# A change to a kernel

A Trainium2 kernel in raw Bass. Each change is traced through the code before it is run; then its result is given, and at the end why.

## The inputs

The reference program's inputs, by name, type and shape:

~~~text
L0_attn_u: float32 [2, 1024, 128]
L0_attn_in_proj_w: float32 [776, 128]
L0_attn_conv1d_w: float32 [512, 1, 7]
L0_attn_conv1d_b: float32 [512]
L0_attn_dt_bias: float32 [4]
L0_attn_A_log: float32 [4]
L0_attn_D_w: float32 [4, 256]
L0_attn_D_b: float32 [4]
L0_attn_rms_w: float32 [256]
L0_attn_outproj_w: float32 [128, 256]
L0_ffn_ln1_w: float32 [4, 128]
L0_ffn_ln2_w: float32 [4, 128]
L0_ffn_wq: float32 [4, 128, 1024]
L0_ffn_wk: float32 [4, 128, 256]
L0_ffn_wv: float32 [4, 128, 256]
L0_ffn_wo: float32 [4, 1024, 128]
L0_ffn_wr: float32 [4, 128, 8]
L0_ffn_wg: float32 [4, 8, 128, 256]
L0_ffn_wu: float32 [4, 8, 128, 256]
L0_ffn_wd: float32 [4, 8, 256, 128]
~~~

## The kernel

This version passes the check below. Parts that the changes do not touch are left out, as marked.

~~~python
from contextlib import ExitStack
import numpy as np
import concourse.bass as bass
from concourse import mybir
F32 = mybir.dt.float32
F32R = mybir.dt.float32r
BF16 = mybir.dt.bfloat16
U32 = mybir.dt.uint32
ALU = mybir.AluOpType
ACT = mybir.ActivationFunctionType
AX = mybir.AxisListType
P = 128
BATCH, SEQ, DM = 2, 1024, 128
TOK = BATCH * SEQ
NT = TOK // P
TB = SEQ // P
CW = 512
NC4 = TOK // CW
SH, SP, SN = 4, 64, 64
DI = SH * SP
TAPS = 7
PAD = TAPS // 2
RMS_EPS = 1e-5
LAYERS, NH, NKV, HD, FF, NE = 4, 16, 4, 64, 256, 8
REP = NH // NKV
QW = REP * HD
WQKV = 2 * QW + 2 * P
WLAY = 2 + NE + NKV * HD
WEXP = 3 * FF
THETA, EPS = 10000.0, 1e-5
CLIP = 100.0
QT_ORDER = [3, 4, 2, 5, 1, 6, 0, 7]
UNITS = [(b, p, qt, hh) for b in range(BATCH) for p in range(REP // 2) for qt in QT_ORDER for hh in range(2)]
NU = len(UNITS)
NPAIR = NU // 2
CHUNKS = [(u, part) for u in range(NU) for part in range(2 if UNITS[u][2] >= 4 else 1)]
CHUNK_OF = {c: n for n, c in enumerate(CHUNKS)}
NCH = len(CHUNKS)
LAG_N, LAG_T, LAG_PV = 1, 3, 3
R_PROB, R_PT = 5, 4
ROPES = SEQ // CW * 3
PARTS = 2 * ROPES
SIDE = {s: ("b1", k) for k, s in enumerate([1, 3, 5] + list(range(11, 29, 2)))}
SIDE |= {33 + 2 * k: ("b0", k) for k in range(PARTS)}
SIDE |= {57: ("wo", 0), 59: ("wo", 1), 7: ("wo", 2), 9: ("wo", 3)}
SPLIT = 29
LAG_HI, LAG_LO = 2, 3
HEAD = 12
SPLIT_1, SPLIT_0 = 4, 12
def chunk(u, part):
    n = CHUNK_OF.get((u % NU, part))
    return None if n is None else u // NU * NCH + n
def last_chunk(u):
    return chunk(u, 1) or chunk(u, 0)
def buffer_before(u):
    r = u % NU
    if r >= R_PROB:
        return u - R_PROB
    return u - r - 1 - (NU - 1 - r) % R_PROB if u >= NU else None
def side(s, last):
    if s < 0 or s % NU not in SIDE:
        return None
    kind, k = SIDE[s % NU]
    owner = s // NU - (kind == "wo" and k >= 2)
    if owner < 0 or last and (owner == 1 or kind == "b0"):
        return None
    return kind, k, owner
def side_before(s, last):
    while s > 0:
        s -= 1
        if side(s, last):
            return side(s, last)
    return None
ARENA = 20480
GU = NC4 * 2
ITER_GU, ITER_Y = 2 * GU, 2 * NC4
def build(nc, u_tok, u_feat, w_in, conv_w, w_scan_out, rope, w_attn, w_o, w_layer, w_expert, out):
    with ExitStack() as ctx:
        def sb(name, shape, dt=F32):
            return ctx.enter_context(nc.sbuf_tensor(name, shape, dt))
        def sem(name):
            return ctx.enter_context(nc.semaphore(name))
        x = sb("x", [P, NT, DM])
        x1 = sb("x1", [P, NT, DM])
        hT = sb("hT", [P, TOK])
        cos_t = sb("cos_t", [P, SEQ])
        sin_t = sb("sin_t", [P, SEQ])
        wqkv = sb("wqkv", [P, WQKV])
        wqk_hi = sb("wqk_hi", [P, WQKV], F32R)
        wqk_lo = sb("wqk_lo", [P, WQKV], F32R)
        h_hi = sb("h_hi", [P, TOK], F32R)
        h_lo = sb("h_lo", [P, TOK], F32R)
        wo = sb("wo", [P, 2, DM])
        wlay = sb("wlay", [P, WLAY])
# ... lines 95 to 123 left out
        at = [0]
        def cut(*dims, new=False):
            if new:
                at[0] = 0
            n = int(np.prod(dims))
            v = arena[:, at[0]:at[0] + n]
            at[0] += n
            assert at[0] <= ARENA
            if len(dims) == 2:
                v = v.rearrange("p (a b) -> p a b", b=dims[1])
            if len(dims) == 3:
                v = v.rearrange("p (a b c) -> p a b c", b=dims[1], c=dims[2])
            return v
        ra = cut(2, CW, new=True)
        rb = cut(2, CW)
        v_all = cut(NT, NKV * HD)
# ... lines 140 to 147 left out
        SEQP = SEQ + 2 * PAD
# ... lines 149 to 165 left out
        def cut_x1(*dims):
            n = int(np.prod(dims))
            v = x1[:, :, :].rearrange("p t d -> p (t d)")[:, x1_at[0]:x1_at[0] + n]
            x1_at[0] += n
            assert x1_at[0] <= NT * DM
            return v.rearrange("p (a b) -> p a b", b=dims[1]) if len(dims) == 2 else v
# ... lines 172 to 193 left out
        ps_s = ctx.enter_context(nc.psum_tensor("ps_s", [P, 2, 2 * CW], F32))
        ps_t = ctx.enter_context(nc.psum_tensor("ps_t", [P, 2, CW], F32))
        ps_o = ctx.enter_context(nc.psum_tensor("ps_o", [P, 2, CW], F32))
        def bank(i):
            if i < 4:
                return ps_s[:, i // 2, (i % 2) * CW:(i % 2 + 1) * CW]
            return (ps_t if i < 6 else ps_o)[:, i % 2, :]
# ... lines 201 to 206 left out
        s_wl = sem("s_wl")
# ... lines 208 to 242 left out
        s_hh = sem("s_hh")
        s_hl = sem("s_hl")
        s_hn = sem("s_hn")
        s_nt = sem("s_nt")
        s_ht = sem("s_ht")
        s_vn = sem("s_vn")
        s_v = sem("s_v")
        s_ve = sem("s_ve")
        s_vg = sem("s_vg")
        s_qk = sem("s_qk")
        s_rc = sem("s_rc")
        s_rs = sem("s_rs")
        s_hi = sem("s_hi")
        s_lo = sem("s_lo")
        s_s = sem("s_s")
        s_m = sem("s_m")
        s_e = sem("s_e")
        s_r = sem("s_r")
# ... lines 261 to 269 left out
        s_alone = sem("s_alone")
# ... lines 271 to 277 left out
        s_ya = sem("s_ya")
        s_fin = sem("s_fin")
        block = ctx.enter_context(nc.Block())
        def scan_unit(v):
            c, b, d = v // 4, v // 2 % 2, v % 2
            return c, b, d, b * TB + (c if d == 0 else TB - 1 - c)
        NV = 4 * TB
        def c_cols(t, d):
            b, lo = t // TB, t % TB * P
            return c_pad[d * SN:(d + 1) * SN, b, lo + 2 * d:lo + 2 * d + P]
        @block.sync
        def _(sp):
            sp.dma_start(wsm[:, :], w_in).then_inc(s_in, 16)
            sp.dma_start(hT[:, :], u_feat).then_inc(s_in, 16)
            sp.dma_start(wqkv[:, 264:318], conv_w).then_inc(s_in, 16)
            sp.dma_start(wqkv[:, 0:264], w_scan_out).then_inc(s_in, 16)
            sp.dma_start(x[:, :, :], u_tok).then_inc(s_u, 16)
            sp.dma_start(cos_t[:, :], rope[0]).then_inc(s_u, 16)
            sp.dma_start(sin_t[:, :], rope[1]).then_inc(s_u, 16)
            sp.dma_start(wlay[:, :], w_layer[0]).then_inc(s_wl, 16)
            sp.dma_start(wo[:, :, :], w_o[0]).then_inc(s_wo, 16)
            for q in range(2):
                sp.dma_start(wexp[:, q, :], w_expert[q]).then_inc(s_we[q], 16)
            sp.wait_ge(s_x, 1)
            sp.dma_start(wqkv[:, :], w_attn[0]).then_inc(s_wa, 16)
            with sp.Fori(0, LAYERS) as layer:
                with sp.Fori(0, NKV) as g:
# ... lines 305 to 307 left out
                    sp.wait_ge(s_ow, it * NC4 + NC4)
                    sp.dma_start(wo[:, :, :], w_o[it + 1]).then_inc(s_wo, 16)
                sp.wait_ge(s_hh, (layer * 2 + 2) * NC4)
                sp.wait_ge(s_rt, layer + 1)
                sp.dma_start(wlay[:, :], w_layer[layer + 1]).then_inc(s_wl, 16)
                with sp.Fori(0, NE // 2) as e2:
                    it = layer * (NE // 2) + e2
# ... lines 315 to 322 left out
            sp.wait_ge(s_wo, 16 * (LAYERS * NKV + 1))
            sp.wait_ge(s_wl, 16 * (LAYERS + 1))
            for q in range(2):
                sp.wait_ge(s_we[q], 16 * (LAYERS * NE // 2 + 1))
        @block.gpsimd
        def _(pool):
            steps = [0]
            def fill(ap, value):
                steps[0] += 1
                pool.memset(ap, value).then_inc(s_cstep, 1)
                return steps[0]
            def keep(ap, pattern, base, ch, fill_value):
                pool.affine_select(out=ap, in_=ap, compare_op=ALU.is_ge, fill=fill_value, base=base,
                                   pattern=pattern, channel_multiplier=ch).then_inc(s_const, 1)
# ... lines 337 to 346 left out
            fill(c_pad[:, :, SEQ + 1:SEQ + 2], 0.0)
            pool.wait_ge(s_cstep, steps[0])
            for m in (ident, ident_b):
                pool.affine_select(out=m[:, :], in_=m[:, :], compare_op=ALU.not_equal, fill=1.0, base=0,
# ... lines 351 to 358 left out
            pool.iota(iota8[:, :], pattern=[[1, NE]], base=0, channel_multiplier=0,
                      allow_small_or_imprecise_dtypes=True).then_inc(s_const, 1)
            pool.wait_ge(s_coef, 1)
            pool.wait_ge(s_tre, NT)
            for t in range(NT):
                ins = pool.tensor_tensor(
# ... lines 365 to 367 left out
            ins.then_inc(s_yi, 1)
            pool.wait_ge(s_coef, 2)
            for v in range(NV):
                c, b, d, t = scan_unit(v)
                if v >= 2:
                    pool.wait_ge(s_eg, v - 1)
                pool.tensor_tensor(
                    a_u[:, v % 2], tri[:, 2 + d, :].unsqueeze(1).to_broadcast([P, SH, P]),
                    a_dt[:, t, d * SH:(d + 1) * SH].unsqueeze(2).to_broadcast([P, SH, P]), ALU.mult)\
                    .then_inc(s_au, 1)
                if v >= 2:
                    pool.wait_ge(s_y, v - 1)
                pool.tensor_tensor(
                    xw[:, v % 2, :].rearrange("p (h e) -> p h e", h=SH),
# ... lines 382 to 384 left out
            def root(n):
                pool.wait_ge(s_var, n)
                pool.tensor_tensor(rstd[:, :], var[:, :], neg_half[:, :], ALU.pow).then_inc(s_pow, 1)
            root(1)
            root(2)
            pool.wait_ge(s_x, 2)
            pool.tensor_copy(x1[:, :, :], x[:, :, :]).then_inc(s_x1, 1)
            with pool.Fori(0, LAYERS) as layer:
                root(layer * 2 + 3)
                def item(half, i):
                    pool.wait_ge(s_rc, half * PARTS + 2 * i + 2)
                    pool.tensor_tensor(ra[:, i % 2, :], ra[:, i % 2, :], rb[:, i % 2, :], ALU.add)\
                        .then_inc(s_rs, 1)
                def group_v(it, g, b):
                    half = slice(b * TB, (b + 1) * TB)
                    pool.sem_inc(s_alone, 1)
                    pool.tensor_copy(v_g[:, half, :], v_all[:, half, bass.ts(g, HD)]).then_inc(s_vg, 1)
                def group(it, g, last):
                    for i in range(ROPES):
                        item(it * 2 + 1, i)
                    pool.wait_ge(s_pv, it * NPAIR + 1)
                    group_v(it, g, 1)
                    if not last:
                        for i in range(ROPES):
                            item(it * 2 + 2, i)
                            if i == 2:
                                pool.wait_ge(s_pv, it * NPAIR + NPAIR // 2)
                                group_v(it, g + 1, 0)
                pool.wait_ge(s_ve, layer * (NT // 2) + NT // 2)
                group_v(layer * NKV, 0, 0)
                for i in range(ROPES):
                    item(layer * NKV * 2, i)
                with pool.Fori(0, NKV - 1) as g:
                    group(layer * NKV + g, g, False)
                group(layer * NKV + NKV - 1, NKV - 1, True)
                root(layer * 2 + 4)
            root(2 * LAYERS + 3)
        @block.scalar
        def _(act):
            for b in range(BATCH):
# ... lines 425 to 432 left out
                for j in range(4):
                    act.wait_ge(s_conv, b * 4 + j + 1)
                    dst = xbT[:, j, b * SEQ:(b + 1) * SEQ] if j < 3 else c_pad[:, b, 1:SEQ + 1]
                    act.activation(dst, dst, ACT.Silu).then_inc(s_silu, 1)
            for t in range(NT):
                act.wait_ge(s_tr, t + 1)
                act.activation(xb[:, t, :], bank(t % 4)[:, 0:DI + P], ACT.Copy).then_inc(s_tre, 1)
            act.activation(exp_a[:, :], hc[:, 8:16], ACT.Exp).then_inc(s_as, 1)
            act.wait_ge(s_vs, 3)
# ... lines 442 to 473 left out
            def norm_out(n, w):
                for c in range(NC4):
                    act.wait_ge(s_nt, n * NC4 + c + 1)
                    act.activation(hT[:, c * CW:(c + 1) * CW], bank(c), ACT.Copy, scale=wlay[:, w:w + 1])\
                        .then_inc(s_ht, 1)
                    act.activation(h_hi[:, c * CW:(c + 1) * CW], bank(c), ACT.Copy, scale=wlay[:, w:w + 1])\
                        .then_inc(s_hh, 1)
            def qk_high(it):
                act.wait_ge(s_wa, it * 16 + 16)
                act.activation(wqk_hi[:, :], wqkv[:, :], ACT.Copy).then_inc(s_qhi, 1)
            def expert_high(q, loads):
                act.wait_ge(s_we[q], loads * 16)
                act.activation(wg_hi[:, q, :], wexp[:, q, 0:2 * FF], ACT.Copy).then_inc(s_ghi, 1)
            qk_high(0)
            with act.Fori(0, LAYERS) as layer:
                act.wait_ge(s_wl, layer * 16 + 16)
                norm_out(layer * 2, 0)
                for i in range(NT // 2):
                    act.wait_ge(s_v, layer * (NT // 2) + i + 1)
                    act.activation(v_all[:, 2 * i:2 * i + 2, :],
                                   bank(4 + i % 4).rearrange("p (t n) -> p t n", t=2), ACT.Copy)\
                        .then_inc(s_ve, 1)
                def high(b, half, i):
                    c, what = i // 3, i % 3
                    cols = slice(b * SEQ + c * CW, b * SEQ + (c + 1) * CW)
                    act.wait_ge(s_rs, half * ROPES + i + 1)
                    if what == 0:
                        act.activation(k_hi[:, cols], ra[:, i % 2, :], ACT.Copy).then_inc(s_hi, 1)
                    else:
                        h = 2 * (what - 1)
                        act.activation(qs[0:HD, h, cols], ra[0:HD, i % 2, :], ACT.Copy, scale=HD ** -0.5)
                        act.activation(qs[HD:P, h + 1, cols], ra[HD:P, i % 2, :], ACT.Copy,
                                       scale=HD ** -0.5).then_inc(s_hi, 1)
                def steps(it, s0, s1, last=False):
                    for s in range(s0, s1):
                        j2 = s - 1 - LAG_T - LAG_PV
                        if j2 >= 0 and j2 % 2 == 0 and not (last and j2 >= NU):
                            j = j2 // 2
                            b, p, qt, _ = UNITS[j2 % NU]
                            col = (b * TB + qt) * P
                            act.wait_ge(s_pv, it * NPAIR + j + 1)
                            act.activation(o_t[:, p, col:col + P], ps_o[:, 0, j % 4 * P:(j % 4 + 1) * P],
                                           ACT.Copy).then_inc(s_oe, 1)
                        u = s - LAG_T
                        if u >= 0 and not (last and u >= NU):
                            for part in range(2 if chunk(u, 1) else 1):
                                n = chunk(u, part)
                                k0, k1 = part * 4, min(UNITS[u % NU][2] + 1, part * 4 + 4)
                                act.wait_ge(s_t, it * NCH + n + 1)
                                if u >= R_PT:
                                    act.wait_ge(s_pv, it * NPAIR + (u - R_PT) // 2 + 1)
                                act.activation(prob_t[:, u % R_PT, k0:k1, :],
                                               ps_t[:, n % 2, 0:(k1 - k0) * P].rearrange("p (k n) -> p k n", n=P),
                                               ACT.Copy).then_inc(s_ev, 1)
                        if not (last and s >= NU):
                            act.wait_ge(s_m, it * NU + s + 1)
                            if buffer_before(s) is not None:
                                act.wait_ge(s_t, it * NCH + last_chunk(buffer_before(s)) + 1)
                            u = s % NU
                            w = (UNITS[u][2] + 1) * P
                            act.activation(prob[:, u % R_PROB, 0:w], ps_s[:, s % 2, 0:w], ACT.Exp,
                                           bias=negmax[:, u:u + 1], accum_out=rowsum[:, u:u + 1])\
                                .then_inc(s_e, 1)
                        if s == SPLIT:
                            act.wait_ge(s_qk, (it * 2 + 2) * PARTS)
                            qk_high(it + 1)
                        got = side(s - LAG_HI, last)
                        if got and got[0] != "wo" and got[1] % 2 == 1:
                            kind, k, o = got
                            if kind == "b1":
                                high(1, (it + o) * 2 + 1, k // 2)
                            else:
                                high(0, (it + o) * 2 + 2, k // 2)
                for i in range(ROPES):
                    high(0, layer * NKV * 2, i)
                steps(layer * NKV, 0, HEAD)
                with act.Fori(0, NKV - 1) as g:
                    steps(layer * NKV + g, HEAD, NU + HEAD)
                steps(layer * NKV + NKV - 1, HEAD, NU + HEAD, last=True)
                act.wait_ge(s_s, (layer + 1) * NKV * NU)
                expert_high(0, layer * (NE // 2) + 1)
# ... lines 555 to 570 left out
        def _(dve):
            vs = [0]
            def step(ins):
                vs[0] += 1
                ins.then_inc(s_vs, 1)
                dve.wait_ge(s_vs, vs[0])
# ... lines 577 to 579 left out
            for b in range(BATCH):
                for j in range(4):
# ... lines 582 to 585 left out
                    for k in range(1, TAPS):
                        cstep[0] += 1
                        dve.wait_ge(s_vn, cstep[0])
                        ins = dve.scalar_tensor_tensor(out=dst, in0=proj[:, j, k:k + SEQ], scalar=cw[:, j, k:k + 1],
                                                       in1=dst, op0=ALU.mult, op1=ALU.add)
                        ins.then_inc(s_vn if k < TAPS - 1 else s_conv, 1)
            N_CONV = cstep[0]
            dve.wait_ge(s_dd, 1)
# ... lines 594 to 665 left out
            def squares(src, width, chain):
                for t in range(NT):
                    ins = dve.tensor_tensor_reduce(out=sq_for(width, t), in0=src[:, t, :], in1=src[:, t, :], scale=1.0,
                                                   scalar=0.0, op0=ALU.mult, op1=ALU.add,
                                                   accum_out=ssq[:, t:t + 1])
                chain(ins)
                dve.tensor_scalar(var[:, :], ssq[:, :], 1.0 / width, EPS, ALU.mult, ALU.add).then_inc(s_var, 1)
            def sq_for(width, t):
                return hn[:, t, :] if width == DM else flat[:, t * DI:(t + 1) * DI]
# ... lines 675 to 688 left out
            def moments(chain):
                for t in range(NT):
                    chain(dve.bn_stats(bn[:, t % 2, :], x[:, t, :]))
                    ins = dve.bn_aggr(mean_var[:, t, :], bn[:, t % 2, :])
                chain(ins)
                dve.tensor_scalar(var[:, :], mean_var[:, :, 1], EPS, None, ALU.add).then_inc(s_var, 1)
            moments(step)
            dve.wait_ge(s_pow, 2)
# ... lines 697 to 701 left out
            def qk_low(it):
                dve.wait_ge(s_qhi, it + 1)
                dve.tensor_tensor(wqk_lo[:, :], wqkv[:, :], wqk_hi[:, :].bitcast(F32), ALU.subtract)\
                    .then_inc(s_qlo, 1)
            def expert_low(q, n):
                dve.wait_ge(s_ghi, n)
                dve.tensor_tensor(wg_lo[:, q, :], wexp[:, q, 0:2 * FF], wg_hi[:, q, :].bitcast(F32), ALU.subtract)\
                    .then_inc(s_glo, 1)
            def h_low(n):
                for c in range(NC4):
                    cols = slice(c * CW, (c + 1) * CW)
                    dve.wait_ge(s_hh, n * NC4 + c + 1)
                    dve.tensor_tensor(h_lo[:, cols], hT[:, cols], h_hi[:, cols].bitcast(F32), ALU.subtract)\
                        .then_inc(s_hl, 1)
            qk_low(0)
            def norm(n, between=None):
                def chain(ins):
                    ins.then_inc(s_vn, 1)
                    dve.wait_ge(s_vn, N_CONV + n + 1)
                squares(x, DM, chain)
                if between:
                    between()
                dve.wait_ge(s_pow, n + 3)
                for t in range(NT):
                    ins = dve.tensor_scalar(hn[:, t, :], x[:, t, :], rstd[:, t:t + 1], None, ALU.mult)
                    if t % 4 == 3:
                        ins.then_inc(s_hn, 1)
            with dve.Fori(0, LAYERS) as layer:
                norm(layer * 2)
                h_low(layer * 2)
                def multiply(half, k, src):
                    i, c = k // 2, k // 6
                    dve.wait_ge(s_qk, half * PARTS + k + 1)
                    if i >= 2:
                        dve.wait_ge(s_lo, half * ROPES + i - 1)
                    dst, table = ((ra, cos_t), (rb, sin_t))[k % 2]
                    dve.tensor_tensor(dst[:, i % 2, :], src, table[:, c * CW:(c + 1) * CW], ALU.mult)\
                        .then_inc(s_rc, 1)
                def low(b, half, i):
                    c, what = i // 3, i % 3
                    cols = slice(b * SEQ + c * CW, b * SEQ + (c + 1) * CW)
                    dve.wait_ge(s_hi, half * ROPES + i + 1)
                    if what == 0:
                        dve.tensor_tensor(k_lo[:, cols], ra[:, i % 2, :], k_hi[:, cols].bitcast(F32),
                                          ALU.subtract).then_inc(s_lo, 1)
                    else:
                        h = 2 * (what - 1)
                        dve.scalar_tensor_tensor(
                            out=qs[HD:P, h, cols], in0=ra[0:HD, i % 2, :], scalar=HD ** -0.5,
                            in1=qs[0:HD, h, cols].bitcast(F32), op0=ALU.mult, op1=ALU.subtract)
                        dve.scalar_tensor_tensor(
                            out=qs[0:HD, h + 1, cols], in0=ra[HD:P, i % 2, :], scalar=HD ** -0.5,
                            in1=qs[HD:P, h + 1, cols].bitcast(F32), op0=ALU.mult, op1=ALU.subtract)\
                            .then_inc(s_lo, 1)
                def add_heads(it, c, src):
                    dve.wait_ge(s_ow, it * NC4 + c + 1)
                    dve.tensor_tensor(x[:, 4 * c:4 * c + 4, :], src.rearrange("p (t d) -> p t d", t=4),
                                      x[:, 4 * c:4 * c + 4, :], ALU.add).then_inc(s_xa, 1)
                def steps(it, s0, s1, last=False):
                    for s in range(s0, s1):
                        if not (last and s >= NU):
                            u = s % NU
                            w = (UNITS[u][2] + 1) * P
                            dve.wait_ge(s_s, it * NU + s + 1)
                            dve.tensor_reduce(negmax[:, u:u + 1], ps_s[:, s % 2, 0:w], AX.X, ALU.max,
                                              negate=True).then_inc(s_m, 1)
                        u = s - LAG_N
                        if u >= 0 and not (last and u >= NU):
                            dve.wait_ge(s_e, it * NU + u + 1)
                            c = u % NU
                            dve.reciprocal(rrow[:, c:c + 1], rowsum[:, c:c + 1]).then_inc(s_r, 1)
                            dve.wait_ge(s_r, it * NU + u + 1)
                            ap = prob[:, c % R_PROB, 0:(UNITS[c][2] + 1) * P]
                            dve.tensor_scalar(ap, ap, rrow[:, c:c + 1], None, ALU.mult).then_inc(s_p, 1)
                        got = side(s - 1, last)
                        if got:
                            kind, k, o = got
                            if kind == "wo":
                                add_heads(it + o, k, ps_o[:, 1, :])
                            else:
                                multiply((it + o) * 2 + (1 if kind == "b1" else 2), k, ps_o[:, 1, :])
                        got = side(s - LAG_LO, last)
                        if got and got[0] != "wo" and got[1] % 2 == 1:
                            kind, k, o = got
                            if kind == "b1":
                                low(1, (it + o) * 2 + 1, k // 2)
                            else:
                                low(0, (it + o) * 2 + 2, k // 2)
                        if s == SPLIT:
                            qk_low(it + 1)
                half = layer * NKV * 2
                for k in range(PARTS + 2):
                    if k < PARTS:
                        multiply(half, k, bank(k % 4))
                    if k >= 3 and k % 2 == 1:
                        low(0, half, k // 2 - 1)
                steps(layer * NKV, 0, HEAD)
                with dve.Fori(0, NKV - 1) as g:
                    steps(layer * NKV + g, HEAD, NU + HEAD)
                steps(layer * NKV + NKV - 1, HEAD, NU + HEAD, last=True)
                dve.wait_ge(s_xa, (layer + 1) * NKV * NC4)
                xf = x[:, :, :].rearrange("p t d -> p (t d)")
                rv = [0]
                def rstep(ins, alone=False):
                    rv[0] += 1
                    ins.then_inc(s_rv, 1)
                    dve.wait_ge(s_rv, layer * 14 + rv[0])
                    if alone:
                        dve.sem_inc(s_alone, 1)
# ... lines 811 to 814 left out
                dve.wait_ge(s_rt, layer + 1)
                dve.tensor_reduce(r1[:, :], logits, AX.X, ALU.max).then_inc(s_rmax, 1)
                dve.wait_ge(s_rmax, layer + 1)
                rstep(dve.tensor_tensor(pe_[:, :, :], logits, r1[:, :].unsqueeze(2).to_broadcast([P, NT, NE]),
# ... lines 819 to 883 left out
        def _(pe):
# ... lines 885 to 933 left out
            for v in range(NV + 1):
                if v < NV:
# ... lines 936 to 943 left out
                    pe.matmul(bank(2 + v % 2)[:, 0:P], xbT[rows, 2, t * P:(t + 1) * P], c_cols(t, d),
                              start=True, stop=True).then_inc(s_eg, 1)
                if v >= 1:
                    products(v - 1)
# ... lines 948 to 975 left out
            pe.wait_ge(s_x, 1)
            def split_product(dst, w_hi, w_lo, cols):
                pe.matmul(dst, w_hi, h_hi[:, cols], start=True, stop=False)
                pe.matmul(dst, w_hi, h_lo[:, cols], start=False, stop=False)
                return pe.matmul(dst, w_lo, h_hi[:, cols], start=False, stop=True)
            def norm_t(n):
                for c in range(NC4):
                    pe.wait_ge(s_hn, n * NC4 + c + 1)
                    for t4 in range(4):
                        ins = pe.transpose(bank(c)[:, t4 * P:(t4 + 1) * P], hn[:, 4 * c + t4, :], ident[:, :])
                    ins.then_inc(s_nt, 1)
            with pe.Fori(0, LAYERS) as layer:
                norm_t(layer * 2)
                pe.wait_ge(s_wl, layer * 16 + 16)
                for i in range(NT // 2):
                    pe.wait_ge(s_ht, layer * 2 * NC4 + i // 2 + 1)
                    if i >= 4:
                        pe.wait_ge(s_ve, layer * (NT // 2) + i - 3)
                    for k in range(2):
                        t = 2 * i + k
                        ins = pe.matmul(bank(4 + i % 4)[:, k * 256:(k + 1) * 256], hT[:, t * P:(t + 1) * P],
                                        wlay[:, 2 + NE:WLAY], start=True, stop=True)
                    ins.then_inc(s_v, 1)
                def part(k, b, dst):
                    i = k // 2
                    c, what = i // 3, i % 3
                    col = 2 * QW if what == 0 else (what - 1) * P
                    col += k % 2 * (P if what == 0 else QW)
                    split_product(dst, wqk_hi[:, col:col + P], wqk_lo[:, col:col + P],
                                  slice(b * SEQ + c * CW, b * SEQ + (c + 1) * CW)).then_inc(s_qk, 1)
                def heads_out(it, c, dst):
                    for t4 in range(4):
                        t = 4 * c + t4
                        for p in range(2):
                            ins = pe.matmul(dst[:, t4 * P:(t4 + 1) * P], o_t[:, p, t * P:(t + 1) * P],
                                            wo[:, p, :], start=(p == 0), stop=(p == 1))
                    ins.then_inc(s_ow, 1)
                def steps(it, s0, s1, last=False):
                    for s in range(s0, s1):
                        if not (last and s >= NU):
                            b, p, qt, hh = UNITS[s % NU]
                            if s % (NU // 2) == 0:
                                pe.wait_ge(s_lo, (it * 2 + s // (NU // 2)) * ROPES + ROPES)
                            if s >= 2:
                                pe.wait_ge(s_e, it * NU + s - 1)
# ... lines 1021 to 1045 left out
                        if j2 >= 0 and j2 % 2 == 0 and not (last and j2 >= NU):
                            j = j2 // 2
                            b, p, qt, _ = UNITS[j2 % NU]
                            if j % (NPAIR // 2) == 0:
                                pe.wait_ge(s_vg, it * 2 + j // (NPAIR // 2) + 1)
                            pe.wait_ge(s_ev, it * NCH + last_chunk(j2 + 1) + 1)
                            if j >= 1:
# ... lines 1053 to 1058 left out
                                        start=(kt == 0), stop=(kt == qt))
                            ins.then_inc(s_pv, 1)
                        got = side(s, last)
                        if got:
                            kind, k, o = got
                            before = side_before(s, last)
                            if before is None:
                                pe.wait_ge(s_rc, (it * 2 + 1) * PARTS)
                            elif before[0] == "wo":
                                pe.wait_ge(s_xa, (it + before[2]) * NC4 + before[1] + 1)
                            else:
                                pe.wait_ge(s_rc, ((it + before[2]) * 2 + (1 if before[0] == "b1" else 2)) * PARTS
                                           + before[1] + 1)
                            if kind == "b1":
                                part(k, 1, ps_o[:, 1, :])
                            if kind == "b0":
                                if k == 0:
                                    pe.wait_ge(s_qlo, it + o + 2)
                                part(k, 0, ps_o[:, 1, :])
                            if kind == "wo":
                                if k == 0:
                                    pe.wait_ge(s_wo, (it + o) * 16 + 16)
                                if k % 2 == 0:
                                    pe.wait_ge(s_oe, (it + o) * NPAIR + (k // 2 + 1) * NPAIR // 2)
                                heads_out(it + o, k, ps_o[:, 1, :])
                half = layer * NKV * 2
                pe.wait_ge(s_qlo, layer * NKV + 1)
                for k in range(PARTS):
                    if k % (PARTS // 2) == 0:
                        pe.wait_ge(s_hl, layer * 2 * NC4 + k // (PARTS // 2) + 1)
                    if k >= 4:
                        pe.wait_ge(s_rc, half * PARTS + k - 3)
                    part(k, 0, bank(k % 4))
                pe.wait_ge(s_hl, (layer * 2 + 1) * NC4)
                pe.wait_ge(s_ve, layer * (NT // 2) + NT // 2)
                steps(layer * NKV, 0, HEAD)
                with pe.Fori(0, NKV - 1) as g:
                    steps(layer * NKV + g, HEAD, NU + HEAD)
                steps(layer * NKV + NKV - 1, HEAD, NU + HEAD, last=True)
                pe.wait_ge(s_xa, (layer + 1) * NKV * NC4)
                norm_t(layer * 2 + 1)
                for t in range(NT):
                    pe.wait_ge(s_ht, layer * 2 * NC4 + NC4 + t // 4 + 1)
                    ins = pe.matmul(ps_o[:, 0, t * NE:(t + 1) * NE], hT[:, t * P:(t + 1) * P], wlay[:, 2:2 + NE],
                                    start=True, stop=True)
                ins.then_inc(s_rt, 1)
                with pe.Fori(0, NE // 2) as e2:
                    it = layer * (NE // 2) + e2
                    pe.wait_ge(s_rv, layer * 14 + 2)
                    pe.wait_ge(s_hl, (layer * 2 + 2) * NC4)
                    pe.wait_ge(s_glo, layer * (NE + 1) + e2 * 2 + 1)
                    for m in range(ITER_GU + 2):
# ... lines 1111 to 1135 left out
def layouts(a):
    def tokens(v):
        return np.ascontiguousarray(v.reshape(NT, P, DM).transpose(1, 0, 2))
# ... lines 1139 to 1149 left out
    def rows(v):
        return np.broadcast_to(v[None], (P, v.size))
    small = np.concatenate([cw, cb, rms, rows(a["L0_attn_dt_bias"]), rows(a["L0_attn_dt_bias"]),
                            rows(a["L0_attn_A_log"]), rows(a["L0_attn_A_log"]), rows(a["L0_attn_D_b"])], axis=1)
    wout = a["L0_attn_outproj_w"].T.reshape(2, P, DM).transpose(1, 0, 2).reshape(P, -1)
    dw = a["L0_attn_D_w"].T.reshape(2, P, SH).transpose(1, 0, 2).reshape(P, -1)
    scan_out = np.concatenate([wout, dw], axis=1)
    inv = (np.float32(1.0) / np.float32(THETA) ** (np.arange(0, HD, 2, dtype=np.float32) / np.float32(HD)))
    f = np.arange(SEQ, dtype=np.float32)[:, None] * inv.astype(np.float32)
    c, s = np.cos(f).T, np.sin(f).T
    rope = np.stack([np.concatenate([c, c, c, c]), np.concatenate([-s, s, -s, s])]).astype(np.float32)
    half = np.concatenate([np.arange(HD // 2, HD), np.arange(HD // 2)])
    wq = a["L0_ffn_wq"].reshape(LAYERS, DM, NKV, REP, HD)
    wk = a["L0_ffn_wk"].reshape(LAYERS, DM, NKV, 1, HD)
    attn = np.concatenate([wq, wq[..., half], wk, wk, wk[..., half], wk[..., half]], axis=3)
    attn = attn.transpose(0, 2, 1, 3, 4).reshape(LAYERS * NKV, DM, WQKV)
    w_o = a["L0_ffn_wo"].reshape(LAYERS, NKV, 2, P, DM).transpose(0, 1, 3, 2, 4).reshape(LAYERS * NKV, P, 2, DM)
    lay = np.concatenate([a["L0_ffn_ln1_w"][:, :, None], a["L0_ffn_ln2_w"][:, :, None], a["L0_ffn_wr"],
                          a["L0_ffn_wv"]], axis=2)
    wd = a["L0_ffn_wd"].reshape(LAYERS, NE, 2, P, DM).transpose(0, 1, 3, 2, 4).reshape(LAYERS, NE, P, 2 * DM)
    exp = np.concatenate([a["L0_ffn_wg"], a["L0_ffn_wu"], wd], axis=3).reshape(LAYERS * NE, P, -1)
    def ahead(v, n):
        return np.concatenate([v, v[:n]])
# ... lines 1173 to 1176 left out
def kernel(**inputs):
    import concourse.bacc as bacc
    from concourse.bass_utils import run_bass_kernel_spmd
    arrays = {n: np.ascontiguousarray(v) for n, v in layouts({k: np.asarray(v) for k, v in inputs.items()}).items()}
    nc = bacc.Bacc("TRN2", target_bir_lowering=False, num_devices=1)
    aps = {n: nc.dram_tensor(n, v.shape, F32, kind="ExternalInput").ap() for n, v in arrays.items()}
    out = nc.dram_tensor("out", (P, NT, DM), F32, kind="ExternalOutput").ap()
    build(nc, out=out, **aps)
    r = run_bass_kernel_spmd(nc, [arrays], core_ids=[0])
    return r.results[0]["out"].transpose(1, 0, 2).reshape(BATCH, SEQ, DM)
~~~

## The check

Each version is built for the chip and then run in the instruction-level simulator with its race detector on. The run must end, and the outputs must be finite and agree with the reference within bounds. A version can fail by a data race, a semaphore race, a deadlock, NaN or inf, wrong values, a read of memory that it has not written, or a refusal by the build. The simulator fills memory that was never written with NaN and refuses most reads of bytes that still belong to an earlier tile. The race detector takes semaphore waits and drains, with what follows from them, as order. Queue order serves between TensorE's matmuls and transposes, except in the row-tile case below; on another engine it does not order a compute instruction's write after an earlier compute instruction's read, whatever the distance. It also counts as data races, when nothing orders them, two engines on one PSUM bank and 32-partition quadrant, reads included; two matmuls from different row tiles of one tiling mode into one bank and quadrant; and two Pool instructions in which different Q7 cores both read or both write the same 16 partitions, the cores being counted from each operand's start partition. A wait on an engine's compute instruction covers its earlier compute instructions. Most reads of SBUF or PSUM bytes last written under another tensor's name are refused, padding included.

## Change 1, to the kernel above

~~~diff
--- before.py
+++ after.py
@@ -24,7 +24,7 @@
 LAYERS, NH, NKV, HD, FF, NE = 4, 16, 4, 64, 256, 8
 REP = NH // NKV
 QW = REP * HD
-WQKV = 2 * QW + 2 * P
+WQKV = QW + P
 WLAY = 2 + NE + NKV * HD
 WEXP = 3 * FF
 THETA, EPS = 10000.0, 1e-5
@@ -39,12 +39,12 @@
 LAG_N, LAG_T, LAG_PV = 1, 3, 3
 R_PROB, R_PT = 5, 4
 ROPES = SEQ // CW * 3
-PARTS = 2 * ROPES
-SIDE = {s: ("b1", k) for k, s in enumerate([1, 3, 5] + list(range(11, 29, 2)))}
-SIDE |= {33 + 2 * k: ("b0", k) for k in range(PARTS)}
-SIDE |= {57: ("wo", 0), 59: ("wo", 1), 7: ("wo", 2), 9: ("wo", 3)}
-SPLIT = 29
-LAG_HI, LAG_LO = 2, 3
+ROT = HD // 2
+SIDE = {s: ("b1", k) for k, s in enumerate([1, 4, 11, 14, 17, 20])}
+SIDE |= {29 + 3 * k: ("b0", k) for k in range(ROPES)}
+SIDE |= {51: ("wo", 0), 53: ("wo", 1), 7: ("wo", 2), 9: ("wo", 3)}
+SPLIT = 22
+LAG_HI, LAG_LO = 5, 6
 HEAD = 12
 SPLIT_1, SPLIT_0 = 4, 12
 def chunk(u, part):
@@ -65,6 +65,8 @@
     if owner < 0 or last and (owner == 1 or kind == "b0"):
         return None
     return kind, k, owner
+def half_of(it, item):
+    return (it + item[2]) * 2 + (1 if item[0] == "b1" else 2)
 def side_before(s, last):
     while s > 0:
         s -= 1
@@ -85,6 +87,7 @@
         hT = sb("hT", [P, TOK])
         cos_t = sb("cos_t", [P, SEQ])
         sin_t = sb("sin_t", [P, SEQ])
+        q_sb = sb("q_sb", [P, 2, CW])
         wqkv = sb("wqkv", [P, WQKV])
         wqk_hi = sb("wqk_hi", [P, WQKV], F32R)
         wqk_lo = sb("wqk_lo", [P, WQKV], F32R)
@@ -251,6 +254,8 @@
         s_vg = sem("s_vg")
         s_qk = sem("s_qk")
         s_rc = sem("s_rc")
+        s_qc = sem("s_qc")
+        s_rp = sem("s_rp")
         s_rs = sem("s_rs")
         s_hi = sem("s_hi")
         s_lo = sem("s_lo")
@@ -281,6 +286,10 @@
         def scan_unit(v):
             c, b, d = v // 4, v // 2 % 2, v % 2
             return c, b, d, b * TB + (c if d == 0 else TB - 1 - c)
+        def rotated(engine, i, n, src):
+            c, m = i // 3, n ^ 1
+            to, fr = slice(n * ROT, (n + 1) * ROT), slice(m * ROT, (m + 1) * ROT)
+            return engine.tensor_tensor(rb[to, i % 2, :], src[fr, :], sin_t[fr, c * CW:(c + 1) * CW], ALU.mult)
         NV = 4 * TB
         def c_cols(t, d):
             b, lo = t // TB, t % TB * P
@@ -391,8 +400,13 @@
             pool.tensor_copy(x1[:, :, :], x[:, :, :]).then_inc(s_x1, 1)
             with pool.Fori(0, LAYERS) as layer:
                 root(layer * 2 + 3)
-                def item(half, i):
-                    pool.wait_ge(s_rc, half * PARTS + 2 * i + 2)
+                def item(half, i, shared=False):
+                    pool.wait_ge(s_qc, half * ROPES + i + 1)
+                    for n in range(2 if shared else 4):
+                        ins = rotated(pool, i, n, q_sb[:, i % 2, :])
+                    ins.then_inc(s_rp, 1)
+                    pool.wait_ge(s_rp, half * ROPES + i + 1)
+                    pool.wait_ge(s_rc, half * ROPES + i + 1)
                     pool.tensor_tensor(ra[:, i % 2, :], ra[:, i % 2, :], rb[:, i % 2, :], ALU.add)\
                         .then_inc(s_rs, 1)
                 def group_v(it, g, b):
@@ -410,10 +424,10 @@
                             if i == 2:
                                 pool.wait_ge(s_pv, it * NPAIR + NPAIR // 2)
                                 group_v(it, g + 1, 0)
+                for i in range(ROPES):
+                    item(layer * NKV * 2, i, shared=True)
                 pool.wait_ge(s_ve, layer * (NT // 2) + NT // 2)
                 group_v(layer * NKV, 0, 0)
-                for i in range(ROPES):
-                    item(layer * NKV * 2, i)
                 with pool.Fori(0, NKV - 1) as g:
                     group(layer * NKV + g, g, False)
                 group(layer * NKV + NKV - 1, NKV - 1, True)
@@ -488,11 +502,11 @@
             with act.Fori(0, LAYERS) as layer:
                 act.wait_ge(s_wl, layer * 16 + 16)
                 norm_out(layer * 2, 0)
-                for i in range(NT // 2):
-                    act.wait_ge(s_v, layer * (NT // 2) + i + 1)
-                    act.activation(v_all[:, 2 * i:2 * i + 2, :],
-                                   bank(4 + i % 4).rearrange("p (t n) -> p t n", t=2), ACT.Copy)\
-                        .then_inc(s_ve, 1)
+                def copy_q(half, i, src):
+                    act.wait_ge(s_qk, half * ROPES + i + 1)
+                    if i >= 2:
+                        act.wait_ge(s_rs, half * ROPES + i - 1)
+                    act.activation(q_sb[:, i % 2, :], src, ACT.Copy).then_inc(s_qc, 1)
                 def high(b, half, i):
                     c, what = i // 3, i % 3
                     cols = slice(b * SEQ + c * CW, b * SEQ + (c + 1) * CW)
@@ -535,17 +549,23 @@
                                            bias=negmax[:, u:u + 1], accum_out=rowsum[:, u:u + 1])\
                                 .then_inc(s_e, 1)
                         if s == SPLIT:
-                            act.wait_ge(s_qk, (it * 2 + 2) * PARTS)
+                            act.wait_ge(s_qk, (it * 2 + 2) * ROPES)
                             qk_high(it + 1)
+                        got = side(s - 1, last)
+                        if got and got[0] != "wo":
+                            copy_q(half_of(it, got), got[1], ps_o[:, 1, :])
                         got = side(s - LAG_HI, last)
-                        if got and got[0] != "wo" and got[1] % 2 == 1:
-                            kind, k, o = got
-                            if kind == "b1":
-                                high(1, (it + o) * 2 + 1, k // 2)
-                            else:
-                                high(0, (it + o) * 2 + 2, k // 2)
-                for i in range(ROPES):
-                    high(0, layer * NKV * 2, i)
+                        if got and got[0] != "wo":
+                            high(got[0] == "b1", half_of(it, got), got[1])
+                for i in range(NT // 2):
+                    if i < ROPES:
+                        copy_q(layer * NKV * 2, i, bank(i % 4))
+                    if i >= 1 and i - 1 < ROPES:
+                        high(0, layer * NKV * 2, i - 1)
+                    act.wait_ge(s_v, layer * (NT // 2) + i + 1)
+                    act.activation(v_all[:, 2 * i:2 * i + 2, :],
+                                   bank(4 + i % 4).rearrange("p (t n) -> p t n", t=2), ACT.Copy)\
+                        .then_inc(s_ve, 1)
                 steps(layer * NKV, 0, HEAD)
                 with act.Fori(0, NKV - 1) as g:
                     steps(layer * NKV + g, HEAD, NU + HEAD)
@@ -729,14 +749,16 @@
             with dve.Fori(0, LAYERS) as layer:
                 norm(layer * 2)
                 h_low(layer * 2)
-                def multiply(half, k, src):
-                    i, c = k // 2, k // 6
-                    dve.wait_ge(s_qk, half * PARTS + k + 1)
+                def multiply(half, i, src, shared=False):
+                    c = i // 3
+                    dve.wait_ge(s_qk, half * ROPES + i + 1)
                     if i >= 2:
                         dve.wait_ge(s_lo, half * ROPES + i - 1)
-                    dst, table = ((ra, cos_t), (rb, sin_t))[k % 2]
-                    dve.tensor_tensor(dst[:, i % 2, :], src, table[:, c * CW:(c + 1) * CW], ALU.mult)\
-                        .then_inc(s_rc, 1)
+                    ins = dve.tensor_tensor(ra[:, i % 2, :], src, cos_t[:, c * CW:(c + 1) * CW], ALU.mult)
+                    if shared:
+                        for n in range(2, 4):
+                            ins = rotated(dve, i, n, src)
+                    ins.then_inc(s_rc, 1)
                 def low(b, half, i):
                     c, what = i // 3, i % 3
                     cols = slice(b * SEQ + c * CW, b * SEQ + (c + 1) * CW)
@@ -779,22 +801,17 @@
                             if kind == "wo":
                                 add_heads(it + o, k, ps_o[:, 1, :])
                             else:
-                                multiply((it + o) * 2 + (1 if kind == "b1" else 2), k, ps_o[:, 1, :])
+                                multiply(half_of(it, got), k, ps_o[:, 1, :])
                         got = side(s - LAG_LO, last)
-                        if got and got[0] != "wo" and got[1] % 2 == 1:
-                            kind, k, o = got
-                            if kind == "b1":
-                                low(1, (it + o) * 2 + 1, k // 2)
-                            else:
-                                low(0, (it + o) * 2 + 2, k // 2)
+                        if got and got[0] != "wo":
+                            low(got[0] == "b1", half_of(it, got), got[1])
                         if s == SPLIT:
                             qk_low(it + 1)
-                half = layer * NKV * 2
-                for k in range(PARTS + 2):
-                    if k < PARTS:
-                        multiply(half, k, bank(k % 4))
-                    if k >= 3 and k % 2 == 1:
-                        low(0, half, k // 2 - 1)
+                for i in range(ROPES + 1):
+                    if i < ROPES:
+                        multiply(layer * NKV * 2, i, bank(i % 4), shared=True)
+                    if i >= 1:
+                        low(0, layer * NKV * 2, i - 1)
                 steps(layer * NKV, 0, HEAD)
                 with dve.Fori(0, NKV - 1) as g:
                     steps(layer * NKV + g, HEAD, NU + HEAD)
@@ -986,21 +1003,9 @@
                     ins.then_inc(s_nt, 1)
             with pe.Fori(0, LAYERS) as layer:
                 norm_t(layer * 2)
-                pe.wait_ge(s_wl, layer * 16 + 16)
-                for i in range(NT // 2):
-                    pe.wait_ge(s_ht, layer * 2 * NC4 + i // 2 + 1)
-                    if i >= 4:
-                        pe.wait_ge(s_ve, layer * (NT // 2) + i - 3)
-                    for k in range(2):
-                        t = 2 * i + k
-                        ins = pe.matmul(bank(4 + i % 4)[:, k * 256:(k + 1) * 256], hT[:, t * P:(t + 1) * P],
-                                        wlay[:, 2 + NE:WLAY], start=True, stop=True)
-                    ins.then_inc(s_v, 1)
-                def part(k, b, dst):
-                    i = k // 2
+                def project(i, b, dst):
                     c, what = i // 3, i % 3
-                    col = 2 * QW if what == 0 else (what - 1) * P
-                    col += k % 2 * (P if what == 0 else QW)
+                    col = QW if what == 0 else (what - 1) * P
                     split_product(dst, wqk_hi[:, col:col + P], wqk_lo[:, col:col + P],
                                   slice(b * SEQ + c * CW, b * SEQ + (c + 1) * CW)).then_inc(s_qk, 1)
                 def heads_out(it, c, dst):
@@ -1063,34 +1068,48 @@
                             kind, k, o = got
                             before = side_before(s, last)
                             if before is None:
-                                pe.wait_ge(s_rc, (it * 2 + 1) * PARTS)
+                                pass
                             elif before[0] == "wo":
                                 pe.wait_ge(s_xa, (it + before[2]) * NC4 + before[1] + 1)
                             else:
-                                pe.wait_ge(s_rc, ((it + before[2]) * 2 + (1 if before[0] == "b1" else 2)) * PARTS
-                                           + before[1] + 1)
+                                pe.wait_ge(s_rc, half_of(it, before) * ROPES + before[1] + 1)
+                                pe.wait_ge(s_qc, half_of(it, before) * ROPES + before[1] + 1)
                             if kind == "b1":
-                                part(k, 1, ps_o[:, 1, :])
+                                project(k, 1, ps_o[:, 1, :])
                             if kind == "b0":
                                 if k == 0:
                                     pe.wait_ge(s_qlo, it + o + 2)
-                                part(k, 0, ps_o[:, 1, :])
+                                project(k, 0, ps_o[:, 1, :])
                             if kind == "wo":
                                 if k == 0:
                                     pe.wait_ge(s_wo, (it + o) * 16 + 16)
                                 if k % 2 == 0:
                                     pe.wait_ge(s_oe, (it + o) * NPAIR + (k // 2 + 1) * NPAIR // 2)
                                 heads_out(it + o, k, ps_o[:, 1, :])
-                half = layer * NKV * 2
                 pe.wait_ge(s_qlo, layer * NKV + 1)
-                for k in range(PARTS):
-                    if k % (PARTS // 2) == 0:
-                        pe.wait_ge(s_hl, layer * 2 * NC4 + k // (PARTS // 2) + 1)
-                    if k >= 4:
-                        pe.wait_ge(s_rc, half * PARTS + k - 3)
-                    part(k, 0, bank(k % 4))
+                pe.wait_ge(s_wl, layer * 16 + 16)
+                for i in range(4 + NT // 2):
+                    k = {0: 0, 1: 1, 2: 2, 3: 3, 6: 4, 8: 5}.get(i)
+                    if k is not None:
+                        pe.wait_ge(s_hl, layer * 2 * NC4 + k // 3 + 1)
+                        if k >= 4:
+                            pe.wait_ge(s_rc, layer * NKV * 2 * ROPES + k - 3)
+                            pe.wait_ge(s_qc, layer * NKV * 2 * ROPES + k - 3)
+                        project(k, 0, bank(k % 4))
+                    if i >= 4:
+                        v = i - 4
+                        pe.wait_ge(s_ht, layer * 2 * NC4 + v // 2 + 1)
+                        if v >= 4:
+                            pe.wait_ge(s_ve, layer * (NT // 2) + v - 3)
+                        for k in range(2):
+                            t = 2 * v + k
+                            ins = pe.matmul(bank(4 + v % 4)[:, k * 256:(k + 1) * 256], hT[:, t * P:(t + 1) * P],
+                                            wlay[:, 2 + NE:WLAY], start=True, stop=True)
+                        ins.then_inc(s_v, 1)
                 pe.wait_ge(s_hl, (layer * 2 + 1) * NC4)
                 pe.wait_ge(s_ve, layer * (NT // 2) + NT // 2)
+                pe.wait_ge(s_rc, layer * NKV * 2 * ROPES + ROPES)
+                pe.wait_ge(s_qc, layer * NKV * 2 * ROPES + ROPES)
                 steps(layer * NKV, 0, HEAD)
                 with pe.Fori(0, NKV - 1) as g:
                     steps(layer * NKV + g, HEAD, NU + HEAD)
@@ -1157,11 +1176,10 @@
     inv = (np.float32(1.0) / np.float32(THETA) ** (np.arange(0, HD, 2, dtype=np.float32) / np.float32(HD)))
     f = np.arange(SEQ, dtype=np.float32)[:, None] * inv.astype(np.float32)
     c, s = np.cos(f).T, np.sin(f).T
-    rope = np.stack([np.concatenate([c, c, c, c]), np.concatenate([-s, s, -s, s])]).astype(np.float32)
-    half = np.concatenate([np.arange(HD // 2, HD), np.arange(HD // 2)])
+    rope = np.stack([np.concatenate([c, c, c, c]), np.concatenate([s, -s, s, -s])]).astype(np.float32)
     wq = a["L0_ffn_wq"].reshape(LAYERS, DM, NKV, REP, HD)
     wk = a["L0_ffn_wk"].reshape(LAYERS, DM, NKV, 1, HD)
-    attn = np.concatenate([wq, wq[..., half], wk, wk, wk[..., half], wk[..., half]], axis=3)
+    attn = np.concatenate([wq, wk, wk], axis=3)
     attn = attn.transpose(0, 2, 1, 3, 4).reshape(LAYERS * NKV, DM, WQKV)
     w_o = a["L0_ffn_wo"].reshape(LAYERS, NKV, 2, P, DM).transpose(0, 1, 3, 2, 4).reshape(LAYERS * NKV, P, 2, DM)
     lay = np.concatenate([a["L0_ffn_ln1_w"][:, :, None], a["L0_ffn_ln2_w"][:, :, None], a["L0_ffn_wr"],
~~~

### Trace

1. The hunks, in order.
- Constants: `WQKV` 768 to 384; `PARTS` replaced by `ROPES` (6); new `SIDE`, `SPLIT = 22`, `LAG_HI, LAG_LO = 5, 6`.
- `half_of` is added.
- `q_sb` [128, 2, 512] F32 and semaphores `s_qc`, `s_rp` are added.
- `rotated` multiplies 32 partitions of a source by `sin_t` and writes `rb` on the neighbouring 32 partitions.
- Pool `item` runs `rotated`, waits on `s_rp` and `s_rc`, then adds; the layer's first items move before `group_v`.
- ACT gains `copy_q` (PSUM to `q_sb`); `high` runs once per item; V evacuation is interleaved with it.
- DVE `multiply` writes `ra` alone, or with `shared` also `rb[64:128]`.
- PE: `project` replaces `part`; V products are interleaved; waits on `s_qc` are added.
- Layout: the sine signs are permuted and the rotated weight copies dropped.

2. Space and columns. `q_sb` adds 4096 B per partition; three weight tensors each lose 384 × 4 B, 4608 B in all, so the total falls by 512 B. The setup slices `wqkv[:, 264:318]` and `[:, 0:264]` fit in 384. The columns are 0 and 128 for the query pairs and `QW` = 256 for the key; the layout has 4·64 + 2·64 = 384. These agree.

3. Is the rotation right? For n = 0 the output is `rb[0:32]`, and the inputs are `src[32:64]` and `sin_t[32:64]`. The new table holds -s there, which the old table had on rows 0 to 31. For n = 1, `rb[32:64]` gets `src[0:32]` times s, again the old sign. The dropped weights gave the same swapped halves. The values agree.

4. Are the new operands legal? Pool reads `q_sb` and `sin_t`, both SBUF, at the same start partition, and writes SBUF. DVE's shared form reads `src` in PSUM and `sin_t` in SBUF: one PSUM input, as the Trainium skill on PSUM permits. ACT reads PSUM and writes SBUF. Nothing printed here is refused.

5. Who fills `rb` before the first add? In the layer head Pool writes n = 0, 1 (partitions 0 to 63) and DVE writes n = 2, 3 (64 to 127). The add waits `s_rp` and `s_rc`, each to item i + 1. In steps Pool writes all four quarters, then waits `s_rp`. Every byte is written, and the wait also orders writes by one Q7 core before reads by another.

6. Is buffer reuse ordered? `copy_q` for i = 2 waits `s_rs` to half·6 + 1, so item 0's add is done, and that add came after the wait on item 0's `s_rp`. `multiply` for i = 2 waits `s_lo` to half·6 + 1, hence after ACT's `high(0)`. For i = 0 and 1 of a new half there is no such wait, but ACT's last `high` of b1 is at slot 25 and the b0 copy at slot 30; DVE's last `low` is at slot 26 and its multiply at slot 30, with waits on its own `s_r` between. Those reuses close.

7. Deadlock in the head? PE issues projections 0 to 3, V 0, V 1, projection 4, V 2, V 3, projection 5, V 4. Projection 4 needs `s_rc` and `s_qc` at 1; projection 5 needs them at 2. ACT copies item 0, drains V 0, copies item 1, then waits in `high(0)` for Pool's first add. That add needs only `s_qc` 1, `s_rc` 1 and Pool's own `s_rp`. DVE multiplies 0 and 1, doing `low(0)` after `high(0)`. At the end ACT's copy 5 precedes its wait for V 5, and PE gives projection 5 before V 4. No cycle appears.

8. Deadlock in steps? A middle case is b0 k = 2 at slot 35. Its multiply is at slot 36 and needs `low(0)`, at slot 29 + 6 = 35. Its copy at ACT slot 36 needs add 0, whose inputs came at slot 30. PE's next projection, at 38, needs `s_rc` and `s_qc` of k = 2. At `SPLIT` 22 ACT waits for (it·2 + 2)·6 projections; b1's last is at slot 20. On the last trip `side` drops owner 1 and b0, on all engines alike. The order is consistent.

9. What now reads each projected bank? In the head DVE runs `multiply(layer * NKV * 2, i, bank(i % 4), shared=True)` and ACT runs `copy_q(layer * NKV * 2, i, bank(i % 4))`. For i = 0 both read bank 0, columns 0 to 511; DVE's `ra` product and ACT's copy both cover all 128 partitions. Formerly only DVE read this product. Does a wait put one reader after the other?

10. In layer 0, `copy_q` waits `s_qk` to 1, and its `s_rs` wait is skipped because i < 2. `multiply` waits the same `s_qk` to 1, with `s_lo` skipped. PE's single increment releases both. `s_qc` is waited on by Pool and PE, and `s_rc` by Pool and PE; neither ACT before the copy nor DVE before the multiply waits on the other's semaphore. ACT's copy 0 and DVE's multiply 0 are therefore unordered on bank 0, in all four quadrants.

11. Does an indirect chain order them later? For i = 2 ACT waits for `s_rs` of item 0 and DVE for `s_lo` of item 0; both concern `ra` and `rb` of an older item. The readers of bank 2 both follow `s_qk` 3, and neither follows the other.

12. The steps path: PE projects b1 k = 0 into `ps_o[:, 1, :]`, bank 7, at slot 1. At slot 2 DVE does its max (`s_m` 3), waits `s_e` 2, normalizes unit 1 and multiplies from bank 7. ACT at slot 2 waits `s_m` 3, runs the exponential of unit 2 and copies bank 7. DVE's multiply comes after the `s_m` increment, so `s_m` does not cover it. The `s_e` 2 that DVE awaits is from unit 1, before ACT's copy. Unordered again, in both directions.

13. PE's waits on both `s_rc` and `s_qc` guard only the next write to the bank; they do not separate the two readers. The Trainium skill's PSUM page says a ScalarE read together with a VectorE read of one bank and quadrant raises the collision error, reads included. The check counts such a pair as a data race, so agreeing read-only access does not excuse it.

14. A remaining place: Pool's add of item i and the quarter products of item i + 1 assign different cores to a 16-partition group, counted from start partition (partitions 32 to 47: core 2, then core 0). The copy feeding item i + 1 only waits for add i - 1, so this pair also lacks a printed wait. Their bytes differ, yet the check's wording about the same 16 partitions may catch it too. It is the same kind of failure.

15. Weighing: values, space and progress hold up in the printed lines. The PSUM pair of step 10 is missing an order on every schedule, from the first projection in layer 0, and recurs for each b0 or b1 side item. Forecast: the race detector should report a data race, ACT's copy against DVE's multiply on one PSUM bank, before any output is compared.

Verdict before the run: it fails with a data race (chance of passing: 4 in 100).

### Result

The version failed with a data race.

~~~text
PsumBankConflict: PSUM bank conflict (core 0): PE WRITE(ps_s) and the earlier Activation READ(ps_s) both use PSUM bank 1, partitions 0-31, and nothing orders them: the earlier instruction is Activation instruction #203 and engine PE is only synchronized with Activation instructions through #201.
Prior Instruction I-1025 : ACT Activation out=[dt.float32r@h_hi_set+512:[[2048, 128], [1, 512]]] in=[dt.float32@ps_s_set+512:[[2048, 128], [1, 512]], 0, dt.float32@wlay_set:[[266, 128], [1, 1]], 0] func=ActivationFunctionType.Copy  update:S[s_hh]++1
Current Instruction I-6902 :  PE Matmult wait:S[s_hl]>=R[PE_tmp_6859] out=[dt.float32@ps_s_set+512:[[2048, 128], [1, 512]]] in=[dt.float32r@h_hi_set:[[2048, 128], [1, 512]], dt.float32r@wqk_hi_set:[[384, 128], [1, 128]]] start_tensor_calc=True stop_tensor_calc=False tile_size=(128, 128) tile_position=(0, 0) 
~~~

## Trying a fix

The matmul writes `ps_s` bank 1 from weight column 0 and token column 0: layer-head `project(1, 0, bank(1))`. `norm_out`'s `h_hi` activation reads bank 1 for chunk 1. The new `s_hl` target, `k // 3 + 1`, is 1 for `k` = 1 and covers only chunk 0. Thus PE knows Activation through #201, and the read is #203. Moving V products behind projections 0 to 3 removed their `s_ht` and `s_ve` protection. Bank `k` needs chunk `k`'s `s_hl`, capped at four. The same missing-order slip remains at steps 9 to 12's PSUM readers and step 14's Pool pair; `group_v` before quarter products is another. Copy must precede multiply, and full-width Pool work must finish before quarters. These waits retain the new order.

~~~diff
--- before.py
+++ after.py
@@ -410,8 +410,10 @@
                     pool.tensor_tensor(ra[:, i % 2, :], ra[:, i % 2, :], rb[:, i % 2, :], ALU.add)\
                         .then_inc(s_rs, 1)
+                    pool.wait_ge(s_rs, half * ROPES + i + 1)
                 def group_v(it, g, b):
                     half = slice(b * TB, (b + 1) * TB)
                     pool.sem_inc(s_alone, 1)
                     pool.tensor_copy(v_g[:, half, :], v_all[:, half, bass.ts(g, HD)]).then_inc(s_vg, 1)
+                    pool.wait_ge(s_vg, it * 2 + b + 1)
                 def group(it, g, last):
                     for i in range(ROPES):
@@ -424,5 +426,5 @@
                             if i == 2:
                                 pool.wait_ge(s_pv, it * NPAIR + NPAIR // 2)
-                                group_v(it, g + 1, 0)
+                                group_v(it + 1, g + 1, 0)
                 for i in range(ROPES):
                     item(layer * NKV * 2, i, shared=True)
@@ -753,4 +755,5 @@
                     c = i // 3
                     dve.wait_ge(s_qk, half * ROPES + i + 1)
+                    dve.wait_ge(s_qc, half * ROPES + i + 1)
                     if i >= 2:
                         dve.wait_ge(s_lo, half * ROPES + i - 1)
@@ -1092,5 +1095,5 @@
                     k = {0: 0, 1: 1, 2: 2, 3: 3, 6: 4, 8: 5}.get(i)
                     if k is not None:
-                        pe.wait_ge(s_hl, layer * 2 * NC4 + k // 3 + 1)
+                        pe.wait_ge(s_hl, layer * 2 * NC4 + min(k, NC4 - 1) + 1)
                         if k >= 4:
                             pe.wait_ge(s_rc, layer * NKV * 2 * ROPES + k - 3)
~~~

Projections 0 to 3 now wait for chunks 0 to 3, closing the reported bank reuse. ACT's copy precedes DVE's multiply on every projected bank; that copy never waits for the same multiply, so no cycle appears. Pool's self-waits match counts of six adds and one value copy per half, including layer boundaries. No space is added. A hidden race in left-out code or an unexpected conflict among the quarter products remains possible, but the printed orders close. Chance of passing: 77 in 100.

The patched version passed the check.

The run, not repeated on a chip, had the bank waits, the PSUM reader order and the Pool waits together and tested none of them alone. By the printed lines it is the raised `s_hl` counts that order the reported pair; the count for bank 0's first projection was already 1 and is unchanged. "Copy must precede multiply" is too strong: either order separates the readers. The overlap of ACT's copy with DVE's multiply on one bank is given up, as is Pool's free run from an add or `group_v` into later work. The moved projections stay.

## Why change 1 failed

The deciding rule is the check's: two engines on one PSUM bank and quadrant need an order. Before the change, PE's V loop from i = 4 waited for `s_ve`, which ACT raises only after all of `norm_out`, so every later projection was safe. The Trainium skill's PSUM page makes it real on a chip: overlapping accesses collide and return wrong reads, and an earlier overwrite destroys the chunk.

The trace in hindsight. The verdict was right but rested on another pair than the one reported. Step 10 decided it, on ACT and DVE both reading bank 0, and step 15 is false in forecasting "ACT's copy against DVE's multiply on one PSUM bank" as the reported pair. Step 7 listed PE's order correctly but tested it for deadlock only; it did not ask who last read banks 0 to 3, or which waits left with the V loop.

The pairs of steps 10 and 12 were not reported, so the failing run does not settle them, nor step 14's Pool pair. The patched version orders them all: DVE waits for `s_qc` before the multiply, and Pool waits for its own `s_rs` after each add. Its pass does not show which of these waits the check would have demanded.

To carry over. When a change moves matmuls ahead of a block on the same queue, list the waits that block supplied and, for each PSUM bank now written earlier, check that a remaining wait covers the last access by another engine to that very bank.
